# A change to a kernel

A Trainium2 kernel in raw Bass. Each change is traced through the code before it is run; then its result is given, and at the end why.

## The inputs

From the reference program:

~~~python
kernel_name = 'mk_gnn_preln_d2_gnn_r8_2fd842'
~~~

The reference program's inputs, by name, type and shape:

~~~text
x: float32 [6250, 128]
src: int32 [200000]
dst: int32 [200000]
edge_attr_128: float32 [200000, 128]
edge_weight: float32 [200000]
L0_gnn_W: float32 [128, 128]
L0_gnn_a: float32 [1, 256]
L1_gnn_W1: float32 [3, 128, 128]
L1_gnn_b1: float32 [3, 128]
L1_gnn_g_mlp: float32 [3, 128]
L1_gnn_be_mlp: float32 [3, 128]
L1_gnn_W2: float32 [3, 128, 128]
L1_gnn_b2: float32 [3, 128]
L1_gnn_g_out: float32 [3, 128]
L1_gnn_be_out: float32 [3, 128]
~~~

## The kernel

This version passes the check below. Parts that the changes do not touch are left out, as marked.

~~~python
from contextlib import ExitStack
import concourse.bass as bass
from concourse import mybir
ALU = mybir.AluOpType
ACT = mybir.ActivationFunctionType
# ... lines 6 to 11 stand in the diff
NODES = 6250
EDGES = 200000
LAYERS = 3
BLOCKS = -(-NODES // P)
LAST = NODES - (BLOCKS - 1) * P
COLS = BLOCKS * P
CHUNK = 512
CHUNKS = -(-COLS // CHUNK)
U = 11
GROUP = P * U
GROUPS = EDGES // GROUP
# ... lines 23 to 40 stand in the diff
        def sb(name, shape, dt=F32):
# ... lines 42 to 74 stand in the diff
        sum_idx = sb("sum_idx", [P, 2, U], I32)
        s_src = sb("s_src", [P, U])
        z = sb("z", [P, U])
# ... lines 78 to 80 left out
        s1 = sb("s1", [P, BLOCKS])
        stat = sb("stat", [P, 8, BLOCKS])
        ident = sb("ident", [P, P])
        lower = sb("lower", [P, P])
        iota_row = sb("iota_row", [P, P])
        iota_p = sb("iota_p", [P, 1])
        own_row = sb("own_row", [P, 1])
        shifts = sb("shifts", [P, MAX_WINDOWS + 1])
        dmax = sb("dmax", [P, GROUPS + 1])
        dneg = sb("dneg", [P, GROUPS + 1])
# ... lines 91 to 96 stand in the diff
        first_i = sb("first_i", [1, GROUPS + 1], I32)
        W_sb = sb("W_sb", [P, D])
        a_sb = sb("a_sb", [P, 2 * D])
        W1_sb = sb("W1_sb", [P, LAYERS, D])
        W2_sb = sb("W2_sb", [P, LAYERS, D])
        par = sb("par", [P, 6, LAYERS])
        bn = sb("bn", [P, CHUNKS, 6])
# ... lines 104 to 111 stand in the diff
        s_step = sem("vector_step")
        s_att_row, s_gin_row = sem("att_rows_stored"), [sem(f"gin_rows_stored{n}") for n in range(LAYERS)]
        s_extent, s_extents = sem("extents_by_partition"), sem("extents_of_groups")
        s_windows = sem("windows_listed")
        s_var, s_std = sem("variance_ready"), sem("deviation_ready")
        s_normed = [sem(f"normed{n}") for n in range(2)]
        TURNS = ["att_in", "gin_in"] + [f"gin_out{n}" for n in range(LAYERS)]
        s_turned = {t: sem(f"turned_{t}") for t in TURNS}
# ... lines 120 to 134 stand in the diff
        s_g = [[sem(f"gathered{n}{s}") for s in range(2)] for n in range(LAYERS)]
        s_idxs = [[sem(f"src_loaded{n}{s}") for s in range(2)] for n in range(LAYERS)]
        s_attr = [[sem(f"attr_loaded{n}{s}") for s in range(2)] for n in range(LAYERS)]
        s_raw = [[sem(f"message_summed{n}{s}") for s in range(2)] for n in range(LAYERS)]
        s_msg = [[sem(f"message_ready{n}{s}") for s in range(2)] for n in range(LAYERS)]
        s_free = [[sem(f"message_used{n}{s}") for s in range(2)] for n in range(LAYERS)]
# ... lines 141 to 164 stand in the diff
            return [(b, LAST if b == BLOCKS - 1 else P) for b in range(4 * c, min(4 * c + 4, BLOCKS))]
        @block.sync
        def _(sp):
            def store_rows(to, done):
                sp.dma_start(to[0:whole].rearrange("(b p) d -> p b d", p=P), by_block(flat[:, 0:whole])).then_inc(done, 16)
# ... lines 170 to 173 left out
            sp.dma_start(nodes[0:LAST, BLOCKS - 1, :], x[whole:NODES]).then_inc(s_nodes, 16)
            sp.dma_start(W_sb[:, :], W).then_inc(s_small, 16)
            sp.dma_start(a_sb[:, :], a[0].partition_broadcast(P)).then_inc(s_small, 16)
            sp.dma_start(W1_sb[:, :, :], W1.rearrange("l d n -> d l n")).then_inc(s_small, 16)
            sp.dma_start(W2_sb[:, :, :], W2.rearrange("l d n -> d l n")).then_inc(s_small, 16)
# ... lines 179 to 209 stand in the diff
                    sp.wait_ge(s_h_kept, CHUNKS)
                to = agg if n == 0 else work
                sp.dma_start(to[:, 0:BLOCKS * ROW].rearrange("p (b c) -> p b c", c=ROW),
                             t[0:COLS].rearrange("(b p) c -> p b c", p=P)).then_inc(s_table, 16)
            sp.wait_ge(s_normed[1], 1)
            store_rows(gin_rows[0], s_gin_row[0])
            for n in range(LAYERS):
# ... lines 217 to 228 left out
                to, done = (gin_rows[n + 1], s_gin_row[n + 1]) if n + 1 < LAYERS else (out, s_out)
# ... lines 230 to 234 left out
        def _(pool):
# ... lines 236 to 238 left out
            pool.affine_select(out=ident[:, :], in_=ident[:, :], compare_op=ALU.is_equal, fill=0.0,
                               base=0, pattern=[[-1, P]], channel_multiplier=1).then_inc(s_const, 1)
            pool.affine_select(out=lower[:, :], in_=lower[:, :], compare_op=ALU.is_gt, fill=0.0,
                               base=0, pattern=[[-1, P]], channel_multiplier=1).then_inc(s_const, 1)
# ... lines 243 to 246 left out
            pool.iota(own_row[:, :], [[1, 1]], base=NODES, channel_multiplier=1,
                      allow_small_or_imprecise_dtypes=True).then_inc(s_const, 1)
            pool.iota(shifts[:, :], [[WINDOW, MAX_WINDOWS + 1]], base=0, channel_multiplier=0,
                      allow_small_or_imprecise_dtypes=True).then_inc(s_const, 1)
# ... lines 251 to 292 stand in the diff
                    pool.wait_ge(s_idxs[n][slot], 16 * (i + 1))
                    pool.wait_ge(s_free[n][slot], i)
                    pool.wait_ge(s_gin_row[n], 32)
                    pool.sem_inc(s_pool, 1)
                    for k in range(u):
                        pool.indirect_dma_start(
                            out=gath[0:p, slot, k, 0:D], out_offset=None, in_=gin_rows[n],
                            in_offset=bass.IndirectOffsetOnAxis(ap=src_i[0:p, slot, k:k + 1], axis=0),
# ... lines 301 to 308 left out
        def _(act):
            def copy_turned(name, to):
                for c in range(CHUNKS):
                    act.wait_ge(s_turned[name], c + 1)
                    bank = 6 + c % 2
# ... lines 314 to 319 left out
            for c in range(CHUNKS):
                act.wait_ge(s_h, c + 1)
                nb = len(blocks_of(c))
                act.activation(att[:, 4 * c:4 * c + nb, 0:D],
                               ps[:, 4 + c % 2, 0:nb * D].rearrange("p (b d) -> p b d", d=D), ACT.Copy).then_inc(s_h_kept, 1)
            def attend(i, slot, p, u):
# ... lines 326 to 338 stand in the diff
                for slot in range(2):
                    attend(i, slot, P, U)
            attend(PAIRS, 0, TAIL, 1)
# ... lines 342 to 347 left out
            for n in range(LAYERS):
# ... lines 349 to 353 left out
                        messages(i, slot, P, U)
                messages(PAIRS, 0, TAIL, 1)
                for m in range(2):
# ... lines 357 to 373 stand in the diff
            def link(ins):
                steps[0] += 1
                ins.then_inc(s_step, 1)
                vec.wait_ge(s_step, steps[0])
            def spread(t, n):
                return t.unsqueeze(2).to_broadcast([P, BLOCKS, n])
            def norm(n):
# ... lines 381 to 390 left out
                vec.scalar_tensor_tensor(h3, h3, 0.0, spread(stat[:, 5, :], D), ALU.max, ALU.mult).then_inc(s_normed[n], 1)
            vec.memset(nodes[96:P, BLOCKS - 1, :], 0.0).then_inc(s_pad, 1)
            vec.memset(attr[:, 0, :, :], 0.0).then_inc(s_zero, 1)
# ... lines 394 to 416 stand in the diff
            vec.tensor_copy(count_i[:, :], win_f[:, 0, :])
# ... lines 418 to 424 stand in the diff
            vec.wait_ge(s_copied["att_in"], CHUNKS)
            h3 = att[:, :, 0:D]
            link(vec.tensor_tensor(prod, h3, a_sb[:, 0:D].unsqueeze(1).to_broadcast([P, BLOCKS, D]), ALU.mult))
# ... lines 428 to 488 stand in the diff
            s3 = sums.rearrange("p (b c) -> p b c", c=ROW)
            w3 = by_block(flat[:, 0:COLS])
            link(vec.tensor_scalar(stat[:, 0, :], s3[:, :, ONE], 0.0, None, ALU.is_equal))
# ... lines 492 to 498 left out
            vec.tensor_scalar(w3, s3[:, :, 0:D], 0.0, None, ALU.min).then_inc(s_min, 1)
            vec.scalar_tensor_tensor(nodes[:, :, :], s3[:, :, 0:D], 0.0, nodes[:, :, :], ALU.max, ALU.add).then_inc(s_resid, 1)
            vec.wait_ge(s_expm, 1)
            vec.wait_ge(s_resid, 1)
# ... lines 503 to 509 stand in the diff
                    vec.wait_ge(s_attr[n][slot], 16 * (i + 1))
                    vec.tensor_tensor(gath[0:p, slot, 0:u, 0:D], gath[0:p, slot, 0:u, 0:D], attr[0:p, slot, 0:u, :],
                                      ALU.add).then_inc(s_raw[n][slot], 1)
                    with vec.Fori(0, count) as w:
                        vec.scalar_tensor_tensor(
                            hot[0:p, 0:u, :], rel.unsqueeze(2).to_broadcast([p, u, WINDOW]), shifts[0:p, bass.ds(w, 1)],
                            iota_row[0:p, 0:WINDOW].unsqueeze(1).to_broadcast([p, u, WINDOW]),
# ... lines 517 to 528 stand in the diff
                        group(i, slot, P, U, listed(base_i, at, NODES - 1), listed(first_i, at, GROUPS * MAX_WINDOWS),
                              listed(count_i, at, MAX_WINDOWS), dst_rel[:, at, :].rearrange("p a k -> p (a k)"))
                at = slice(GROUPS, GROUPS + 1)
                group(PAIRS, 0, TAIL, 1, listed(base_i, at, NODES - 1), listed(first_i, at, GROUPS * MAX_WINDOWS),
                      listed(count_i, at, MAX_WINDOWS), dst_rel[0:TAIL, GROUPS, 0:1])
                for m in range(2):
# ... lines 535 to 550 stand in the diff
                    for b, size in blocks_of(c):
                        to = flat[0:size, b * D:(b + 1) * D]
                        of = ps[0:size, 6 + c % 2, (b % 4) * D:(b % 4 + 1) * D]
                        if n == LAYERS - 1:
                            ins = vec.tensor_tensor(to, of, nodes[0:size, b, :], ALU.add)
                        else:
                            ins = vec.tensor_copy(to, of)
                    ins.then_inc(s_copied[name], 1)
        @block.tensor
        def _(pe):
            def turn(name, of):
                for c in range(CHUNKS):
                    if c >= 2:
                        pe.wait_ge(s_copied[name], c - 1)
                    for b, size in blocks_of(c):
                        ins = of(b, size, ps[:, 6 + c % 2, (b % 4) * P:(b % 4 + 1) * P])
# ... lines 567 to 575 left out
            for c in range(CHUNKS):
# ... lines 577 to 579 left out
                for b, size in blocks_of(c):
                    ins = pe.matmul(ps[:, 4 + c % 2, (b % 4) * D:(b % 4 + 1) * D], agg[:, b * P:(b + 1) * P], W_sb[:, :],
                                    start=True, stop=True)
# ... lines 583 to 610 stand in the diff
                def group(i, slot, p, u, first, count):
                    with pe.Fori(0, count) as w:
                        pe.wait_ge(s_msg[n][slot], i + 1)
                        pe.wait_ge(s_hot[n], first + w)
                        pe.wait_ge(s_agg[n], first + w)
                        for k in range(u):
# ... lines 617 to 625 stand in the diff
                        group(i, slot, P, U, listed(first_i, at, GROUPS * MAX_WINDOWS), listed(count_i, at, MAX_WINDOWS))
                at = slice(GROUPS, GROUPS + 1)
                group(PAIRS, 0, TAIL, 1, listed(first_i, at, GROUPS * MAX_WINDOWS), listed(count_i, at, MAX_WINDOWS))
                pe.wait_ge(s_free[n][0], PAIRS + 1)
# ... lines 630 to 632 left out
                for m in range(2):
                    of, w_sb = (agg, W1_sb) if m == 0 else (flat, W2_sb)
# ... lines 635 to 646 stand in the diff
def kernel(**inputs):
    import numpy as _np
# ... lines 649 to 661 left out
~~~

## The check

Each version is built for the chip and then run in the instruction-level simulator with its race detector on. The run must end, and the outputs must be finite and agree with the reference within bounds. A version can fail by a data race, a semaphore race, a deadlock, NaN or inf, wrong values, a read of memory that it has not written, or a refusal by the build. The simulator fills memory that was never written with NaN and refuses most reads of bytes that still belong to an earlier tile. The race detector takes semaphore waits and drains, with what follows from them, as order. Queue order serves between TensorE's matmuls and transposes, except in the row-tile case below; on another engine it does not order a compute instruction's write after an earlier compute instruction's read, whatever the distance. It also counts as data races, when nothing orders them, two engines on one PSUM bank and 32-partition quadrant, reads included; two matmuls from different row tiles of one tiling mode into one bank and quadrant; and two Pool instructions in which different Q7 cores both read or both write the same 16 partitions, the cores being counted from each operand's start partition. A wait on an engine's compute instruction covers its earlier compute instructions. Most reads of SBUF or PSUM bytes last written under another tensor's name are refused, padding included.

## Change 1, to the kernel above

~~~diff
--- before.py
+++ after.py
@@ -6,6 +6,8 @@
 AX = mybir.AxisListType
 F32 = mybir.dt.float32
 I32 = mybir.dt.int32
+I16 = mybir.dt.int16
+BF16 = mybir.dt.bfloat16
 RED = bass.bass_isa.ReduceOp
 P = 128
 D = 128
@@ -23,18 +25,20 @@
 PAIRS = GROUPS // 2
 TAIL = EDGES - GROUPS * GROUP
 TAIL_AT = GROUPS * GROUP
-ROW = 136
+ROW = D + 2
 ONE, SCORE = D, D + 1
-TABLES = 3
+TABLES = 6
 ACC_ROWS = 50 * P
 ACC_CHUNK = 10
+ATT_ROWS = 50 * P
 WINDOW = 128
 MAX_WINDOWS = -(-NODES // WINDOW)
+LIST = 125
 AGG_COLS = 50 * ROW
 LN_EPS = 1e-05
 BN_EPS = 1e-05
 ALPHA = 0.2
-assert GROUPS % 2 == 0 and 0 < TAIL < P and AGG_COLS >= NODES + WINDOW and ACC_ROWS >= NODES + P
+assert EDGES % LIST == 0 and ATT_ROWS >= NODES + WINDOW and GROUPS % 2 == 0 and 0 < TAIL < P and AGG_COLS >= NODES + WINDOW and ACC_ROWS >= NODES + P
 def build(nc, x, src, dst, edge_attr, edge_weight, W, a, W1, b1, g_mlp, be_mlp, W2, b2, g_out, be_out, out):
     ctx = ExitStack()
     with ctx:
@@ -42,33 +46,39 @@
             return ctx.enter_context(nc.sbuf_tensor(name, shape, dt))
         def sem(name):
             return ctx.enter_context(nc.semaphore(name))
-        att_rows = nc.dram_tensor("att_rows", (COLS, ROW), F32).ap()
+        att_rows = nc.dram_tensor("att_rows", (ATT_ROWS, ROW), F32).ap()
         gin_rows = [nc.dram_tensor(f"gin_rows{n}", (NODES, D), F32).ap() for n in range(LAYERS)]
-        tables = [[nc.dram_tensor(f"sums_by_src{s}{j}", (ACC_ROWS, ROW), F32).ap() for j in range(TABLES)]
-                  for s in range(2)]
+        tables = [nc.dram_tensor(f"sums_by_src{j}", (ACC_ROWS, ROW), F32).ap() for j in range(TABLES)]
+        src_list = nc.dram_tensor("src_16_bits", (EDGES,), I16).ap()
+        dst_list = nc.dram_tensor("dst_16_bits", (EDGES,), I16).ap()
         agg = sb("agg", [P, AGG_COLS])
         nodes = sb("nodes", [P, BLOCKS, D])
         work = sb("work", [P, AGG_COLS])
         att = sb("att", [P, BLOCKS, ROW])
         gath = sb("gath", [P, 2, U, ROW])
         attr = sb("attr", [P, 2, U, D])
-        val = sb("val", [P, U, ROW])
+        val = gath[:, 0, :, :]
         sent = sb("sent", [P, 2, U, ROW])
-        srcb = sb("srcb", [P, 2, GROUP], I32)
-        lo = sb("lo", [P, GROUP], I32)
+        src_row = sb("src_row", [P, 2, GROUP], I16)
+        dst_row = sb("dst_row", [P, 2, GROUP], I16)
+        lo = sb("lo", [P, GROUP], I16)
         lo_hot = sb("lo_hot", [P, GROUP])
-        match = sb("match", [P, U, P])
-        masked = sb("masked", [P, U, P])
-        hot = masked
+        dst_hot = [sb(f"dst_hot{s}", [P, GROUP]) for s in range(2)]
+        hot = dst_hot[0][:, :].rearrange("p (k c) -> p k c", c=WINDOW)
+        window = sb("window", [P, 2, ROW])
+        match = sb("match", [P, 2, U, P])
+        earlier = sb("earlier", [P, U, P], BF16)
+        zeros = sb("zeros", [1, P + CHUNK], BF16)
         dst_rel = sb("dst_rel", [P, GROUPS + 1, U])
-        dst_all = srcb[:, :, :].rearrange("p s e -> p (s e)")[:, 0:(GROUPS + 1) * U].rearrange("p (g k) -> p g k", k=U)
+        src_all = gath[:, :, :, :].rearrange("p s k c -> p (s k c)").bitcast(I32)
+        dst_all = sent[:, :, :, :].rearrange("p s k c -> p (s k c)").bitcast(I32)
+        dst_cols = agg[:, 0:(GROUPS + 1) * U].bitcast(I32).rearrange("p (g k) -> p g k", k=U)
         src_i = sb("src_i", [P, 2, U], I32)
-        dst_i = sb("dst_i", [P, 2, U], I32)
         wgt = sb("wgt", [P, 2, U])
         src_f = sb("src_f", [P, U])
         hi = sb("hi", [P, U], I32)
-        hi_hot = sb("hi_hot", [P, U, BLOCKS])
-        hi_prod = sb("hi_prod", [P, U, BLOCKS])
+        hi_f = sb("hi_f", [P, U])
+        picked = sb("picked", [P, U, BLOCKS])
         rank = sb("rank", [P, U])
         to_own = sb("to_own", [P, U])
         moved = sb("moved", [P, U])
@@ -91,6 +101,9 @@
         gmax = sb("gmax", [P, GROUPS + 1])
         gneg = sb("gneg", [P, GROUPS + 1])
         win_f = sb("win_f", [1, 4, GROUPS + 1])
+        win_slot = sb("win_slot", [1, 4, GROUPS + 1])
+        base_p = sb("base_p", [P, GROUPS + 1])
+        slot_first_i = sb("slot_first_i", [1, GROUPS + 1], I32)
         base_i = sb("base_i", [1, GROUPS + 1], I32)
         span_i = sb("span_i", [1, GROUPS + 1], I32)
         count_i = sb("count_i", [1, GROUPS + 1], I32)
@@ -104,8 +117,22 @@
         bn_mv = sb("bn_mv", [P, 2])
         bn_t = sb("bn_t", [P, 6])
         ps = ctx.enter_context(nc.psum_tensor("ps", [P, 8, CHUNK], F32))
-        ps_score = ps[:, 0:2, :].rearrange("p b (k c) -> p (b k) c", c=64)
         PER = CHUNK // ROW
+        BANKS = -(-U // PER)
+        LEFT = (CHUNK - PER * ROW) // BLOCKS
+        def given(p, k):
+            return ps[0:p, k // PER, k % PER * ROW:(k % PER + 1) * ROW]
+        def summed(p, k):
+            return ps[0:p, BANKS + k // PER, k % PER * ROW:(k % PER + 1) * ROW]
+        def score_bank(k):
+            return min(k // LEFT, BANKS - 1)
+        def scores(p, k):
+            bank = score_bank(k)
+            at = (U - (BANKS - 1) * PER if bank == BANKS - 1 else PER) * ROW + (k - bank * LEFT) * BLOCKS
+            return ps[0:p, bank, at:at + BLOCKS]
+        def spans(u):
+            full = u // PER
+            return ([(0, full, PER)] if full else []) + ([(full, 1, u % PER)] if u % PER else [])
         flat = work[:, :]
         s_nodes, s_dsts, s_small = sem("nodes_loaded"), sem("dsts_loaded"), sem("weights_loaded")
         s_const, s_pad, s_zero, s_zeroed = sem("constants"), sem("nodes_padded"), sem("zeros_set"), sem("tables_zeroed")
@@ -120,15 +147,18 @@
         s_copied = {t: sem(f"turned_copied_{t}") for t in TURNS}
         s_h, s_h_kept, s_att_ready = sem("h_product"), sem("h_kept"), sem("att_ready")
         s_cols = [sem(f"edge_columns_loaded{s}") for s in range(2)]
+        s_lists, s_narrow, s_listed = sem("lists_loaded"), sem("lists_in_16_bits"), sem("lists_stored")
+        s_window = [sem(f"window_loaded{s}") for s in range(2)]
+        s_dsthot = [sem(f"dst_hot_ready{s}") for s in range(2)]
+        s_given = [sem(f"window_given{s}") for s in range(2)]
         s_srcf, s_hi, s_lo, s_lohot = sem("src_f_ready"), sem("hi_ready"), sem("lo_ready"), sem("lo_hot_ready")
-        s_match, s_masked, s_rank = sem("match_ready"), sem("masked_ready"), sem("rank_ready")
+        s_match, s_rank = sem("match_ready"), sem("rank_ready")
         s_own, s_moved, s_idx = sem("to_own_ready"), sem("moved_ready"), sem("sum_idx_ready")
-        s_hihot, s_hisel, s_score, s_ssrc = sem("hi_hot_ready"), sem("hi_prod_ready"), sem("scores_by_block"), sem("s_src_ready")
+        s_hif, s_score, s_ssrc = sem("hi_f_ready"), sem("scores_by_block"), sem("s_src_ready")
         s_z, s_zl, s_ez, s_e = sem("z_ready"), sem("leaky_ready"), sem("exp_ready"), sem("e_ready")
         s_val = [sem(f"val_ready{s}") for s in range(2)]
         s_sums, s_sent = sem("equal_sources_summed"), [sem(f"sent_ready{s}") for s in range(2)]
-        s_gath = [sem(f"att_gathered{s}") for s in range(2)]
-        s_added = [[sem(f"added_to_table{s}{j}") for j in range(TABLES)] for s in range(2)]
+        s_added = [sem(f"added_to_table{j}") for j in range(TABLES)]
         s_table, s_tabled = sem("table_loaded"), sem("table_summed")
         s_min, s_expm = sem("elu_min_ready"), sem("elu_exp_ready")
         s_resid = sem("residual_ready")
@@ -141,24 +171,28 @@
         s_hot = [sem(f"hot_ready{n}") for n in range(LAYERS)]
         s_win = [sem(f"window_summed{n}") for n in range(LAYERS)]
         s_agg = [sem(f"window_added{n}") for n in range(LAYERS)]
-        s_mm = [[sem(f"product{n}{m}") for m in range(2)] for n in range(LAYERS)]
-        s_mmk = [[sem(f"product_kept{n}{m}") for m in range(2)] for n in range(LAYERS)]
-        s_bnv = [[sem(f"bn_var{n}{m}") for m in range(2)] for n in range(LAYERS)]
-        s_bns = [[sem(f"bn_std{n}{m}") for m in range(2)] for n in range(LAYERS)]
-        s_bnp = [[sem(f"bn_scale{n}{m}") for m in range(2)] for n in range(LAYERS)]
-        s_act = [[sem(f"normed_kept{n}{m}") for m in range(2)] for n in range(LAYERS)]
+        s_mm = sem("product")
+        s_mmk = sem("product_kept")
+        s_bnv = sem("bn_var")
+        s_bns = sem("bn_std")
+        s_bnp = sem("bn_scale")
+        s_act = sem("normed_kept")
         s_out = sem("out_stored")
         s_pool = sem("pool_may_go")
         block = ctx.enter_context(nc.Block())
-        def column(i, n, u=U):
-            return n
         def edges(ap, i, slot):
             at = (2 * i + slot) * GROUP
             return ap[at:at + GROUP] if isinstance(i, int) else ap[bass.ds(at, GROUP)]
-        def adds_of(j, u=U):
-            return len(range(j, u, TABLES))
+        def adds(i, slot, k, j):
+            return 16 * (len(range(j, 2 * U, TABLES)) * i + len(range(j, U * slot + k, TABLES)))
+        def narrow(t):
+            return t[0:LIST, :, :].rearrange("p s e -> p (s e)")[:, 0:EDGES // LIST]
+        def window_at(base, w):
+            return nc.s_assert_within(base + w * WINDOW, 0, NODES - 1, skip_runtime_bounds_check_because="a window begins at a destination or before one")
         def by_block(t):
             return t.rearrange("p (b d) -> p b d", d=D)
+        def chunks_before(n, m):
+            return (2 * n + m) * CHUNKS
         def width(c):
             return min(CHUNK, NODES - c * CHUNK)
         def blocks_of(c):
@@ -179,31 +213,47 @@
             with nc.allow_non_contiguous_dma(reason="six small parameters by feature"):
                 for n, t in enumerate((b1, g_mlp, be_mlp, b2, g_out, be_out)):
                     sp.dma_start(par[:, n, :], t.rearrange("l d -> d l")).then_inc(s_small, 16)
-            sp.dma_start(dst_all[:, 0:GROUPS, :], dst[0:TAIL_AT].rearrange("(g p k) -> p g k", p=P, k=U)).then_inc(s_dsts, 16)
-            sp.dma_start(dst_all[0:TAIL, GROUPS, 0:1], dst[TAIL_AT:EDGES].rearrange("(p k) -> p k", k=1)).then_inc(s_dsts, 16)
+            sp.dma_start(src_all[0:LIST, 0:EDGES // LIST], src.rearrange("(p n) -> p n", p=LIST)).then_inc(s_lists, 16)
+            sp.dma_start(dst_all[0:LIST, 0:EDGES // LIST], dst.rearrange("(p n) -> p n", p=LIST)).then_inc(s_lists, 16)
+            sp.dma_start(dst_cols[:, 0:GROUPS, :], dst[0:TAIL_AT].rearrange("(g p k) -> p g k", p=P, k=U)).then_inc(s_dsts, 16)
+            sp.dma_start(dst_cols[0:TAIL, GROUPS, 0:1], dst[TAIL_AT:EDGES].rearrange("(p k) -> p k", k=1)).then_inc(s_dsts, 16)
             sp.wait_ge(s_zero, 1)
-            zeros = attr[:, 0, :, :].rearrange("p k d -> p (k d)")[:, 0:ACC_CHUNK * ROW]
-            for t in tables[0] + tables[1]:
+            none = attr[:, 0, :, :].rearrange("p k d -> p (k d)")[:, 0:ACC_CHUNK * ROW]
+            for t in tables:
                 v = t.rearrange("(p q r) c -> q p (r c)", p=P, r=ACC_CHUNK)
                 for q in range(ACC_ROWS // P // ACC_CHUNK):
-                    sp.dma_start(v[q], zeros).then_inc(s_zeroed, 16)
+                    sp.dma_start(v[q], none).then_inc(s_zeroed, 16)
+            sp.wait_ge(s_narrow, 2)
+            sp.dma_start(src_list.rearrange("(p n) -> p n", p=LIST), narrow(src_row)).then_inc(s_listed, 16)
+            sp.dma_start(dst_list.rearrange("(p n) -> p n", p=LIST), narrow(dst_row)).then_inc(s_listed, 16)
             sp.wait_ge(s_att_ready, 1)
-            sp.dma_start(att_rows.rearrange("(b p) c -> p b c", p=P), att[:, :, :]).then_inc(s_att_row, 16)
-            def load_columns(i, slot, p, u, part):
+            sp.dma_start(att_rows[0:COLS].rearrange("(b p) c -> p b c", p=P), att[:, :, :]).then_inc(s_att_row, 16)
+            sp.dma_start(att_rows[COLS:ATT_ROWS], none[:, 0:ROW]).then_inc(s_att_row, 16)
+            sp.wait_ge(s_listed, 32)
+            sp.wait_ge(s_att_row, 32)
+            sp.wait_ge(s_windows, 1)
+            def listed(t, g, most):
+                return sp.value_load(t[0:1, g], min_val=0, max_val=most)
+            def load_columns(i, slot, p, u, part, g):
                 sp.wait_ge(s_val[slot], i)
-                for to, of in ((src_i, src), (dst_i, dst), (wgt, edge_weight)):
+                for to, of in ((src_i, src), (wgt, edge_weight)):
                     sp.dma_start(to[0:p, slot, 0:u], part(of).rearrange("(p k) -> p k", k=u)).then_inc(s_cols[slot], 16)
-                sp.dma_start(srcb[:, slot, 0:p * u], part(src).partition_broadcast(P)).then_inc(s_cols[slot], 16)
+                for to, of in ((src_row, src_list), (dst_row, dst_list)):
+                    sp.dma_start(to[:, slot, 0:p * u], part(of).partition_broadcast(P)).then_inc(s_cols[slot], 16)
+                base, first, count = (listed(base_i, g, NODES - 1), listed(slot_first_i, g, GROUPS * MAX_WINDOWS),
+                                      listed(count_i, g, MAX_WINDOWS))
+                with sp.Fori(0, count) as w:
+                    sp.wait_ge(s_given[slot], first + w)
+                    sp.dma_start(window[:, slot, :], att_rows[bass.ds(window_at(base, w), WINDOW), :]).then_inc(s_window[slot], 16)
             for slot in range(2):
-                load_columns(0, slot, P, U, lambda of: edges(of, 0, slot))
+                load_columns(0, slot, P, U, lambda of: edges(of, 0, slot), slice(slot, slot + 1))
             with sp.Fori(1, PAIRS) as i:
                 for slot in range(2):
-                    load_columns(i, slot, P, U, lambda of: edges(of, i, slot))
-            load_columns(PAIRS, 0, TAIL, 1, lambda of: of[TAIL_AT:EDGES])
-            for s in range(2):
-                for j in range(TABLES):
-                    sp.wait_ge(s_added[s][j], 16 * (adds_of(j) * PAIRS + (1 if s == 0 and j == 0 else 0)))
-            for n, t in enumerate(tables[0] + tables[1]):
+                    load_columns(i, slot, P, U, lambda of: edges(of, i, slot), bass.ds(2 * i + slot, 1))
+            load_columns(PAIRS, 0, TAIL, 1, lambda of: of[TAIL_AT:EDGES], slice(GROUPS, GROUPS + 1))
+            for j in range(TABLES):
+                sp.wait_ge(s_added[j], adds(PAIRS, 0, 1, j))
+            for n, t in enumerate(tables):
                 if n >= 2:
                     sp.wait_ge(s_tabled, n - 1)
                 else:
@@ -251,42 +301,24 @@
             pool.wait_ge(s_extent, 1)
             pool.partition_all_reduce(gmax[:, :], dmax[:, :], P, RED.max).then_inc(s_extents, 1)
             pool.partition_all_reduce(gneg[:, :], dneg[:, :], P, RED.max).then_inc(s_extents, 1)
-            def gather(i, slot, p, u):
-                pool.wait_ge(s_cols[slot], 64 * (i + 1))
-                pool.wait_ge(s_val[slot], i)
-                pool.wait_ge(s_att_row, 16)
-                pool.sem_inc(s_pool, 1)
+            def add_sums(i, slot, p, u):
+                pool.wait_ge(s_sent[slot], BANKS * (i + 1))
+                pool.wait_ge(s_idx, 2 * i + slot + 1)
+                pool.wait_ge(s_zeroed, 16 * TABLES * (ACC_ROWS // P // ACC_CHUNK))
                 for k in range(u):
-                    pool.indirect_dma_start(
-                        out=gath[0:p, slot, k, :], out_offset=None, in_=att_rows,
-                        in_offset=bass.IndirectOffsetOnAxis(ap=dst_i[0:p, slot, k:k + 1], axis=0),
-                    ).then_inc(s_gath[slot], 16)
-            def add_sums(i, slot, p, u):
-                pool.wait_ge(s_sent[slot], 4 * (i + 1))
-                pool.wait_ge(s_idx, 2 * i + slot + 1)
-                for k in range(u):
-                    j = k % TABLES
-                    pool.wait_ge(s_added[slot][j], 16 * (adds_of(j) * i + k // TABLES))
-                    pool.wait_ge(s_zeroed, 16 * 2 * TABLES * (ACC_ROWS // P // ACC_CHUNK))
+                    j = (U * slot + k) % TABLES
+                    pool.wait_ge(s_added[j], adds(i, slot, k, j))
                     pool.sem_inc(s_pool, 1)
                     pool.indirect_dma_start(
-                        out=tables[slot][j],
+                        out=tables[j],
                         out_offset=bass.IndirectOffsetOnAxis(ap=sum_idx[0:p, slot, k:k + 1], axis=0),
                         in_=sent[0:p, slot, k, :], in_offset=None, compute_op=ALU.add,
-                    ).then_inc(s_added[slot][j], 16)
-            def turn_of(i):
-                gather(i, 1, P, U)
-                add_sums(i, 0, P, U)
-                gather(i + 1, 0, P, U)
-                add_sums(i, 1, P, U)
-            gather(0, 0, P, U)
-            turn_of(0)
-            with pool.Fori(1, PAIRS - 1) as i:
-                turn_of(i)
-            gather(PAIRS - 1, 1, P, U)
-            add_sums(PAIRS - 1, 0, P, U)
-            gather(PAIRS, 0, TAIL, 1)
-            add_sums(PAIRS - 1, 1, P, U)
+                    ).then_inc(s_added[j], 16)
+            for slot in range(2):
+                add_sums(0, slot, P, U)
+            with pool.Fori(1, PAIRS) as i:
+                for slot in range(2):
+                    add_sums(i, slot, P, U)
             add_sums(PAIRS, 0, TAIL, 1)
             for n in range(LAYERS):
                 def gather_group(i, slot, p, u):
@@ -326,13 +358,16 @@
                 act.wait_ge(s_zl, 2 * i + slot + 1)
                 act.activation(ez[0:p, 0:u], zl[0:p, 0:u], ACT.Exp, scale=-1.0).then_inc(s_ez, 1)
                 act.wait_ge(s_sums, 2 * i + slot + 1)
-                for j in range(TABLES):
-                    act.wait_ge(s_added[slot][j], 16 * adds_of(j) * i)
-                for b in range(4):
-                    lo_k, hi_k = PER * b, min(PER * b + PER, U)
-                    act.activation(sent[0:p, slot, lo_k:hi_k, :] if u == U else sent[0:p, slot, 0:1, b * 34:b * 34 + 34],
-                                   (ps[0:p, 2 + b, 0:(hi_k - lo_k) * ROW] if u == U else ps[0:p, 2, b * 34:b * 34 + 34])
-                                   .rearrange("p (k c) -> p k c", c=ROW if u == U else 34), ACT.Copy).then_inc(s_sent[slot], 1)
+                if not (isinstance(i, int) and i == 0):
+                    for j in range(TABLES):
+                        act.wait_ge(s_added[j], adds(i - 1, slot, U, j))
+                if u == U:
+                    for b in range(BANKS):
+                        k, n = PER * b, min(PER, U - PER * b)
+                        act.activation(sent[0:p, slot, k:k + n, :], ps[0:p, BANKS + b, 0:n * ROW].rearrange("p (k c) -> p k c", c=ROW),
+                                       ACT.Copy).then_inc(s_sent[slot], 1)
+                else:
+                    act.activation(sent[0:p, slot, 0, :], summed(p, 0), ACT.Copy).then_inc(s_sent[slot], BANKS)
             for slot in range(2):
                 attend(0, slot, P, U)
             with act.Fori(1, PAIRS) as i:
@@ -357,17 +392,17 @@
                     to = flat if m == 0 else agg
                     for c in range(CHUNKS):
                         w = width(c)
-                        act.wait_ge(s_mm[n][m], c + 1)
+                        act.wait_ge(s_mm, chunks_before(n, m) + c + 1)
                         act.activation(to[:, c * CHUNK:c * CHUNK + w], ps[:, 4 + c % 2, 0:w], ACT.Identity,
-                                       bias=par[:, 3 * m, n:n + 1]).then_inc(s_mmk[n][m], 1)
-                    act.wait_ge(s_bnv[n][m], 1)
-                    act.activation(bn_t[:, 1:2], bn_t[:, 0:1], ACT.Sqrt).then_inc(s_bns[n][m], 1)
-                    act.wait_ge(s_bnp[n][m], 1)
+                                       bias=par[:, 3 * m, n:n + 1]).then_inc(s_mmk, 1)
+                    act.wait_ge(s_bnv, 2 * n + m + 1)
+                    act.activation(bn_t[:, 1:2], bn_t[:, 0:1], ACT.Sqrt).then_inc(s_bns, 1)
+                    act.wait_ge(s_bnp, 2 * n + m + 1)
                     for c in range(CHUNKS):
                         w = width(c)
                         act.activation(to[:, c * CHUNK:c * CHUNK + w], to[:, c * CHUNK:c * CHUNK + w],
                                        ACT.Identity if m == 1 and n == LAYERS - 1 else ACT.Relu,
-                                       bias=bn_t[:, 5:6], scale=bn_t[:, 3:4]).then_inc(s_act[n][m], 1)
+                                       bias=bn_t[:, 5:6], scale=bn_t[:, 3:4]).then_inc(s_act, 1)
         @block.vector
         def _(vec):
             steps = [0]
@@ -394,23 +429,30 @@
             vec.memset(dmax[:, :], 0.0)
             vec.memset(dneg[:, :], -float(NODES))
             vec.memset(att[:, :, ONE:ROW], 0.0)
+            vec.memset(zeros[:, :], 0.0)
+            vec.memset(agg[:, NODES:AGG_COLS], 0.0)
             link(vec.memset(dst_rel[:, :, :], 0.0))
             link(vec.memset(att[:, :, ONE:ONE + 1], 1.0))
             vec.wait_ge(s_dsts, 32)
-            vec.tensor_copy(dst_rel[:, 0:GROUPS, :], dst_all[:, 0:GROUPS, :])
-            link(vec.tensor_copy(dst_rel[0:TAIL, GROUPS, 0:1], dst_all[0:TAIL, GROUPS, 0:1]))
+            vec.tensor_copy(dst_rel[:, 0:GROUPS, :], dst_cols[:, 0:GROUPS, :])
+            link(vec.tensor_copy(dst_rel[0:TAIL, GROUPS, 0:1], dst_cols[0:TAIL, GROUPS, 0:1]))
             vec.tensor_reduce(dmax[:, 0:GROUPS], dst_rel[:, 0:GROUPS, :], AX.X, ALU.max)
             vec.tensor_copy(dmax[0:TAIL, GROUPS:GROUPS + 1], dst_rel[0:TAIL, GROUPS, 0:1])
             link(vec.tensor_reduce(dneg[:, 0:GROUPS], dst_rel[:, 0:GROUPS, :], AX.X, ALU.min))
             vec.tensor_scalar(dneg[:, 0:GROUPS], dneg[:, 0:GROUPS], -1.0, None, ALU.mult)
             vec.tensor_scalar(dneg[0:TAIL, GROUPS:GROUPS + 1], dst_rel[0:TAIL, GROUPS, 0:1], -1.0, None,
                               ALU.mult).then_inc(s_extent, 1)
+            vec.wait_ge(s_lists, 32)
+            for to, of in ((src_row, src_all), (dst_row, dst_all)):
+                vec.tensor_copy(narrow(to), of[0:LIST, 0:EDGES // LIST]).then_inc(s_narrow, 1)
             vec.wait_ge(s_nodes, 32)
             norm(0)
             vec.wait_ge(s_extents, 2)
             link(vec.tensor_tensor(dst_rel[:, :, :], dst_rel[:, :, :],
                                    gneg[:, :].unsqueeze(2).to_broadcast([P, GROUPS + 1, U]), ALU.add))
             vec.tensor_scalar(base_i[:, :], gneg[0:1, :], -1.0, None, ALU.mult)
+            vec.wait_ge(s_const, 8)
+            vec.tensor_scalar(base_p[:, :], gneg[:, :], -1.0, iota_p[:, 0:1], ALU.mult, ALU.add)
             link(vec.tensor_tensor(span_i[:, :], gmax[0:1, :], gneg[0:1, :], ALU.add))
             link(vec.tensor_scalar(span_i[:, :], span_i[:, :], WINDOW.bit_length() - 1, None, ALU.logical_shift_right))
             link(vec.tensor_scalar(win_f[:, 0, :], span_i[:, :], 1.0, None, ALU.add))
@@ -418,7 +460,13 @@
             link(vec.memset(win_f[:, 1, :], 0.0))
             link(vec.tensor_tensor_scan(win_f[:, 2, :], win_f[:, 0, :], win_f[:, 1, :], 0.0, ALU.add, ALU.add))
             link(vec.tensor_tensor(win_f[:, 3, :], win_f[:, 2, :], win_f[:, 0, :], ALU.subtract))
-            vec.tensor_scalar(first_i[:, :], win_f[:, 3, :], 1.0, None, ALU.add).then_inc(s_windows, 1)
+            vec.tensor_scalar(first_i[:, :], win_f[:, 3, :], 1.0, None, ALU.add)
+            for slot in range(2):
+                of_slot = slice(slot, GROUPS + 1, 2)
+                counts = win_f[:, 0, of_slot]
+                link(vec.tensor_tensor_scan(win_slot[:, 0, of_slot], counts, win_f[:, 1, of_slot], 0.0, ALU.add, ALU.add))
+                link(vec.tensor_tensor(win_slot[:, 1, of_slot], win_slot[:, 0, of_slot], counts, ALU.subtract))
+            vec.tensor_scalar(slot_first_i[:, :], win_slot[:, 1, :], 1.0, None, ALU.add).then_inc(s_windows, 1)
             vec.wait_ge(s_small, 160)
             vec.wait_ge(s_h_kept, CHUNKS)
             prod = by_block(flat[:, 0:COLS])
@@ -428,61 +476,78 @@
             link(vec.tensor_reduce(s1[:, :], prod, AX.X, ALU.add))
             link(vec.tensor_tensor(prod, h3, a_sb[:, D:2 * D].unsqueeze(1).to_broadcast([P, BLOCKS, D]), ALU.mult))
             vec.tensor_reduce(att[:, :, SCORE], prod, AX.X, ALU.add).then_inc(s_att_ready, 1)
-            vec.wait_ge(s_const, 8)
-            def attend(i, slot, p, u):
+            vec.wait_ge(s_windows, 1)
+            def listed(t, g, most):
+                return vec.value_load(t[0:1, g], min_val=0, max_val=most)
+            def attend(i, slot, p, u, at):
                 g = 2 * i + slot
-                vec.wait_ge(s_cols[slot], 64 * (i + 1))
-                src_row = srcb[:, slot, 0:p * u]
-                src_kj = src_row.rearrange("p (j k) -> p k j", k=u)
+                first, count = listed(slot_first_i, at, GROUPS * MAX_WINDOWS), listed(count_i, at, MAX_WINDOWS)
+                with vec.Fori(0, count) as w:
+                    vec.wait_ge(s_cols[slot], 64 * (i + 1))
+                    vec.wait_ge(s_given[slot], first + w)
+                    vec.tensor_scalar(dst_hot[slot][:, 0:p * u], dst_row[:, slot, 0:p * u], shifts[:, bass.ds(w, 1)],
+                                      base_p[:, at], ALU.subtract, ALU.is_equal).then_inc(s_dsthot[slot], 1)
+                src_kj = src_row[0:p, slot, 0:p * u].rearrange("p (j k) -> p k j", k=u)
+                vec.tensor_scalar(lo[:, 0:p * u], src_row[:, slot, 0:p * u], P - 1, None, ALU.bitwise_and).then_inc(s_lo, 1)
                 vec.tensor_copy(src_f[0:p, 0:u], src_i[0:p, slot, 0:u]).then_inc(s_srcf, 1)
                 vec.tensor_scalar(hi[0:p, 0:u], src_i[0:p, slot, 0:u], 7, None, ALU.logical_shift_right).then_inc(s_hi, 1)
-                vec.tensor_scalar(lo[:, 0:p * u], src_row, P - 1, None, ALU.bitwise_and).then_inc(s_lo, 1)
                 vec.wait_ge(s_score, g)
                 vec.wait_ge(s_lo, g + 1)
                 vec.tensor_scalar(lo_hot[:, 0:p * u], lo[:, 0:p * u], iota_p[:, 0:1], None, ALU.is_equal).then_inc(s_lohot, 1)
-                vec.wait_ge(s_sums, g)
+                vec.wait_ge(s_hi, g + 1)
+                vec.tensor_copy(hi_f[0:p, 0:u], hi[0:p, 0:u]).then_inc(s_hif, 1)
+                if not (isinstance(i, int) and i == 0):
+                    vec.wait_ge(s_sums, g - 1)
                 vec.wait_ge(s_srcf, g + 1)
-                vec.tensor_tensor(match[0:p, 0:u, 0:p], src_kj[0:p], src_f[0:p, 0:u].unsqueeze(2).to_broadcast([p, u, p]),
+                vec.tensor_tensor(match[0:p, slot, 0:u, 0:p], src_kj, src_f[0:p, 0:u].unsqueeze(2).to_broadcast([p, u, p]),
                                   ALU.is_equal).then_inc(s_match, 1)
-                vec.wait_ge(s_match, g + 1)
-                vec.tensor_tensor(masked[0:p, 0:u, 0:p], match[0:p, 0:u, 0:p],
-                                  lower[0:p, 0:p].unsqueeze(1).to_broadcast([p, u, p]), ALU.mult).then_inc(s_masked, 1)
-                vec.wait_ge(s_masked, g + 1)
-                vec.tensor_reduce(rank[0:p, 0:u], masked[0:p, 0:u, 0:p], AX.X, ALU.add).then_inc(s_rank, 1)
+                for k in range(u):
+                    ins = vec.scalar_tensor_tensor(earlier[0:p, k, 0:p], src_kj[:, k, :], src_f[0:p, k:k + 1], lower[0:p, 0:p],
+                                                   ALU.is_equal, ALU.mult, accum_out=rank[0:p, k:k + 1])
+                ins.then_inc(s_rank, 1)
                 vec.tensor_scalar(to_own[0:p, 0:u], src_f[0:p, 0:u], -1.0, own_row[0:p, 0:1], ALU.mult, ALU.add).then_inc(s_own, 1)
+                vec.wait_ge(s_hif, g + 1)
+                vec.wait_ge(s_score, g + 1)
+                vec.wait_ge(s_given[slot], first + count)
+                for k in range(u):
+                    ins = vec.scalar_tensor_tensor(picked[0:p, k, :], iota_row[0:p, 0:BLOCKS], hi_f[0:p, k:k + 1], scores(p, k),
+                                                   ALU.is_equal, ALU.mult, accum_out=s_src[0:p, k:k + 1])
+                ins.then_inc(s_ssrc, 1)
                 vec.wait_ge(s_rank, g + 1)
                 vec.wait_ge(s_own, g + 1)
                 vec.scalar_tensor_tensor(moved[0:p, 0:u], rank[0:p, 0:u], 1.0, to_own[0:p, 0:u], ALU.min, ALU.mult).then_inc(s_moved, 1)
-                vec.wait_ge(s_moved, g + 1)
-                for j in range(TABLES):
-                    vec.wait_ge(s_added[slot][j], 16 * adds_of(j) * i)
-                vec.tensor_tensor(sum_idx[0:p, slot, 0:u], moved[0:p, 0:u], src_f[0:p, 0:u], ALU.add).then_inc(s_idx, 1)
-                vec.wait_ge(s_hi, g + 1)
-                vec.tensor_tensor(hi_hot[0:p, 0:u, :], iota_row[0:p, 0:BLOCKS].unsqueeze(1).to_broadcast([p, u, BLOCKS]),
-                                  hi[0:p, 0:u].unsqueeze(2).to_broadcast([p, u, BLOCKS]), ALU.is_equal).then_inc(s_hihot, 1)
-                vec.wait_ge(s_hihot, g + 1)
-                vec.wait_ge(s_score, g + 1)
-                vec.tensor_tensor(hi_prod[0:p, 0:u, :], hi_hot[0:p, 0:u, :], ps_score[0:p, 0:u, 0:BLOCKS], ALU.mult).then_inc(s_hisel, 1)
-                vec.wait_ge(s_hisel, g + 1)
-                vec.tensor_reduce(s_src[0:p, 0:u], hi_prod[0:p, 0:u, :], AX.X, ALU.add).then_inc(s_ssrc, 1)
+                def tiles(t, b, banks, n, bank=0):
+                    return t[0:p, b * PER:b * PER + banks * n].rearrange("p (b k) -> p b k", k=n)
+                def given_tiles(b, banks, n):
+                    return ps[0:p, b:b + banks, 0:n * ROW].rearrange("p b (k c) -> p b k c", c=ROW)
                 vec.wait_ge(s_ssrc, g + 1)
-                vec.wait_ge(s_gath[slot], 16 * (U * i + u))
-                vec.tensor_tensor(z[0:p, 0:u], s_src[0:p, 0:u], gath[0:p, slot, 0:u, SCORE], ALU.add).then_inc(s_z, 1)
+                for span in spans(u):
+                    ins = vec.tensor_tensor(tiles(z, *span), tiles(s_src, *span), given_tiles(*span)[:, :, :, SCORE], ALU.add)
+                ins.then_inc(s_z, 1)
                 vec.wait_ge(s_z, g + 1)
                 vec.scalar_tensor_tensor(zl[0:p, 0:u], z[0:p, 0:u], ALPHA, z[0:p, 0:u], ALU.mult, ALU.max).then_inc(s_zl, 1)
+                vec.wait_ge(s_moved, g + 1)
+                if not (isinstance(i, int) and i == 0):
+                    for j in range(TABLES):
+                        vec.wait_ge(s_added[j], adds(i - 1, slot, U, j))
+                vec.tensor_tensor(sum_idx[0:p, slot, 0:u], moved[0:p, 0:u], src_f[0:p, 0:u], ALU.add).then_inc(s_idx, 1)
                 vec.wait_ge(s_ez, g + 1)
                 vec.tensor_tensor(e[0:p, 0:u], ez[0:p, 0:u], wgt[0:p, slot, 0:u], ALU.mult).then_inc(s_e, 1)
+                vec.wait_ge(s_sums, g)
                 vec.wait_ge(s_e, g + 1)
-                vec.tensor_tensor(val[0:p, 0:u, :], gath[0:p, slot, 0:u, :],
-                                  e[0:p, 0:u].unsqueeze(2).to_broadcast([p, u, ROW]), ALU.mult).then_inc(s_val[slot], 1)
+                for span in spans(u):
+                    b, banks, n = span
+                    to = val[0:p, b * PER:b * PER + banks * n, :].rearrange("p (b k) c -> p b k c", k=n)
+                    ins = vec.tensor_tensor(to, given_tiles(*span), tiles(e, *span).unsqueeze(3).to_broadcast([p, banks, n, ROW]), ALU.mult)
+                ins.then_inc(s_val[slot], 1)
             for slot in range(2):
-                attend(0, slot, P, U)
+                attend(0, slot, P, U, slice(slot, slot + 1))
             with vec.Fori(1, PAIRS) as i:
                 for slot in range(2):
-                    attend(i, slot, P, U)
-            attend(PAIRS, 0, TAIL, 1)
+                    attend(i, slot, P, U, bass.ds(2 * i + slot, 1))
+            attend(PAIRS, 0, TAIL, 1, slice(GROUPS, GROUPS + 1))
             sums = agg[:, 0:BLOCKS * ROW]
-            for t in range(1, 2 * TABLES):
+            for t in range(1, TABLES):
                 vec.wait_ge(s_table, 16 * (t + 1))
                 vec.tensor_tensor(sums, sums, work[:, 0:BLOCKS * ROW], ALU.add).then_inc(s_tabled, 1)
                 vec.wait_ge(s_tabled, t)
@@ -503,7 +568,10 @@
             link(vec.scalar_tensor_tensor(nodes[:, :, :], w3, -1.0, nodes[:, :, :], ALU.add, ALU.add))
             norm(1)
             for n in range(LAYERS):
-                vec.wait_ge(s_copied["gin_in"] if n == 0 else s_act[n - 1][1], CHUNKS)
+                if n == 0:
+                    vec.wait_ge(s_copied["gin_in"], CHUNKS)
+                else:
+                    vec.wait_ge(s_act, chunks_before(n, 0))
                 vec.sem_inc(s_agg[n], 1)
                 def group(i, slot, p, u, base, first, count, rel):
                     vec.wait_ge(s_g[n][slot], 16 * (U * i + u))
@@ -517,12 +585,9 @@
                             ALU.subtract, ALU.is_equal).then_inc(s_hot[n], 1)
                         vec.wait_ge(s_win[n], first + w)
                         vec.wait_ge(s_agg[n], first + w)
-                        part = agg[:, bass.ds(nc.s_assert_within(base + w * WINDOW, 0, NODES - 1, skip_runtime_bounds_check_because="a window begins at a destination or before one"), WINDOW)]
+                        part = agg[:, bass.ds(window_at(base, w), WINDOW)]
                         vec.tensor_tensor(part, part, ps[:, 0, 0:WINDOW], ALU.add).then_inc(s_agg[n], 1)
                     vec.sem_inc(s_free[n][slot], 1)
-                def listed(t, g, most):
-                    return vec.value_load(t[0:1, g], min_val=0, max_val=most)
-                vec.wait_ge(s_windows, 1)
                 with vec.Fori(0, PAIRS) as i:
                     for slot in range(2):
                         at = bass.ds(2 * i + slot, 1)
@@ -535,16 +600,16 @@
                     to = flat if m == 0 else agg
                     for c in range(CHUNKS):
                         w = width(c)
-                        vec.wait_ge(s_mmk[n][m], c + 1)
+                        vec.wait_ge(s_mmk, chunks_before(n, m) + c + 1)
                         ins = vec.bn_stats(bn[:, c, :], to[:, c * CHUNK:c * CHUNK + w])
                     link(ins)
                     link(vec.bn_aggr(bn_mv[:, :], bn[:, :, :].rearrange("p c s -> p (c s)")))
-                    vec.tensor_scalar(bn_t[:, 0:1], bn_mv[:, 1:2], BN_EPS, None, ALU.add).then_inc(s_bnv[n][m], 1)
-                    vec.wait_ge(s_bns[n][m], 1)
+                    vec.tensor_scalar(bn_t[:, 0:1], bn_mv[:, 1:2], BN_EPS, None, ALU.add).then_inc(s_bnv, 1)
+                    vec.wait_ge(s_bns, 2 * n + m + 1)
                     link(vec.reciprocal(bn_t[:, 2:3], bn_t[:, 1:2]))
                     link(vec.tensor_tensor(bn_t[:, 3:4], bn_t[:, 2:3], par[:, 3 * m + 1, n:n + 1], ALU.mult))
                     link(vec.tensor_tensor(bn_t[:, 4:5], bn_mv[:, 0:1], bn_t[:, 3:4], ALU.mult))
-                    vec.tensor_tensor(bn_t[:, 5:6], par[:, 3 * m + 2, n:n + 1], bn_t[:, 4:5], ALU.subtract).then_inc(s_bnp[n][m], 1)
+                    vec.tensor_tensor(bn_t[:, 5:6], par[:, 3 * m + 2, n:n + 1], bn_t[:, 4:5], ALU.subtract).then_inc(s_bnp, 1)
                 name = f"gin_out{n}"
                 for c in range(CHUNKS):
                     vec.wait_ge(s_turned[name], c + 1)
@@ -583,28 +648,52 @@
                 ins.then_inc(s_h, 1)
             pe.wait_ge(s_att_ready, 1)
             pe.wait_ge(s_h_kept, CHUNKS)
-            def attend(i, slot, p, u):
+            pe.wait_ge(s_windows, 1)
+            def listed(t, g, most):
+                return pe.value_load(t[0:1, g], min_val=0, max_val=most)
+            for slot in range(2):
+                pe.sem_inc(s_given[slot], 1)
+            def give(i, slot, p, u, at):
                 g = 2 * i + slot
+                first, count = listed(slot_first_i, at, GROUPS * MAX_WINDOWS), listed(count_i, at, MAX_WINDOWS)
+                pe.wait_ge(s_val[1 - slot], i + slot)
+                for bank in range(-(-u // PER)):
+                    pe.matmul(ps[0:p, bank, :], zeros[:, 0:p], zeros[:, P:P + CHUNK], start=True, stop=False)
+                dst_kj = dst_hot[slot][:, 0:p * u].rearrange("p (j k) -> p k j", k=u)
+                with pe.Fori(0, count) as w:
+                    pe.wait_ge(s_dsthot[slot], first + w)
+                    pe.wait_ge(s_window[slot], 16 * (first + w))
+                    for k in range(u):
+                        ins = pe.matmul(given(p, k), dst_kj[:, k, :], window[:, slot, :], start=False, stop=False)
+                    ins.then_inc(s_given[slot], 1)
                 pe.wait_ge(s_lohot, g + 1)
-                pe.wait_ge(s_hisel, g)
                 hot_kj = lo_hot[:, 0:p * u].rearrange("p (j k) -> p k j", k=u)
                 for k in range(u):
-                    ins = pe.matmul(ps_score[0:p, k, 0:BLOCKS], hot_kj[:, k, :], s1[:, :], start=True, stop=True)
+                    ins = pe.matmul(scores(p, k), hot_kj[:, k, :], s1[:, :], start=False,
+                                    stop=(k == u - 1 or score_bank(k + 1) != score_bank(k)))
                 ins.then_inc(s_score, 1)
+            def sum_equal(i, slot, p, u):
                 pe.wait_ge(s_val[slot], i + 1)
-                pe.wait_ge(s_match, g + 1)
-                pe.wait_ge(s_sent[0], 4 * (i + slot))
-                pe.wait_ge(s_sent[1], 4 * i)
+                pe.wait_ge(s_match, 2 * i + slot + 1)
+                pe.wait_ge(s_sent[0], BANKS * (i + slot))
+                pe.wait_ge(s_sent[1], BANKS * i)
                 for k in range(u):
-                    at = (k % PER) * ROW
-                    ins = pe.matmul(ps[0:p, 2 + k // PER, at:at + ROW], match[0:p, k, 0:p], val[0:p, k, :], start=True, stop=True)
+                    ins = pe.matmul(summed(p, k), match[0:p, slot, k, 0:p], val[0:p, k, :], start=True, stop=True)
                 ins.then_inc(s_sums, 1)
-            for slot in range(2):
-                attend(0, slot, P, U)
-            with pe.Fori(1, PAIRS) as i:
-                for slot in range(2):
-                    attend(i, slot, P, U)
-            attend(PAIRS, 0, TAIL, 1)
+            def turn_of(i, at):
+                give(i, 1, P, U, at(1))
+                sum_equal(i, 0, P, U)
+                give(i + 1, 0, P, U, at(2))
+                sum_equal(i, 1, P, U)
+            give(0, 0, P, U, slice(0, 1))
+            turn_of(0, lambda n: slice(n, n + 1))
+            with pe.Fori(1, PAIRS - 1) as i:
+                turn_of(i, lambda n: bass.ds(2 * i + n, 1))
+            give(PAIRS - 1, 1, P, U, slice(GROUPS - 1, GROUPS))
+            sum_equal(PAIRS - 1, 0, P, U)
+            give(PAIRS, 0, TAIL, 1, slice(GROUPS, GROUPS + 1))
+            sum_equal(PAIRS - 1, 1, P, U)
+            sum_equal(PAIRS, 0, TAIL, 1)
             pe.wait_ge(s_normed[1], 1)
             turn("gin_in", to_features)
             for n in range(LAYERS):
@@ -617,9 +706,6 @@
                             ins = pe.matmul(ps[:, 0, 0:WINDOW], gath[0:p, slot, k, 0:D], hot[0:p, k, :],
                                             start=(k == 0), stop=(k == u - 1))
                         ins.then_inc(s_win[n], 1)
-                def listed(t, g, most):
-                    return pe.value_load(t[0:1, g], min_val=0, max_val=most)
-                pe.wait_ge(s_windows, 1)
                 with pe.Fori(0, PAIRS) as i:
                     for slot in range(2):
                         at = bass.ds(2 * i + slot, 1)
@@ -635,12 +721,12 @@
                     for c in range(CHUNKS):
                         w = width(c)
                         if m == 1:
-                            pe.wait_ge(s_act[n][0], c + 1)
+                            pe.wait_ge(s_act, chunks_before(n, 0) + c + 1)
                         if c >= 2:
-                            pe.wait_ge(s_mmk[n][m], c - 1)
+                            pe.wait_ge(s_mmk, chunks_before(n, m) + c - 1)
                         pe.matmul(ps[:, 4 + c % 2, 0:w], w_sb[:, n, :], of[:, c * CHUNK:c * CHUNK + w],
-                                  start=True, stop=True).then_inc(s_mm[n][m], 1)
-                pe.wait_ge(s_act[n][1], CHUNKS)
+                                  start=True, stop=True).then_inc(s_mm, 1)
+                pe.wait_ge(s_act, chunks_before(n, 1) + CHUNKS)
                 turn(f"gin_out{n}", to_nodes)
 _INS = ["x", "src", "dst", "edge_attr_128", "edge_weight", "L0_gnn_W", "L0_gnn_a", "L1_gnn_W1", "L1_gnn_b1",
         "L1_gnn_g_mlp", "L1_gnn_be_mlp", "L1_gnn_W2", "L1_gnn_b2", "L1_gnn_g_out", "L1_gnn_be_out"]
~~~

### Trace

1. Inventory, in diff order.
- Constants: ROW 136→130, TABLES 3→6, plus LIST=125, ATT_ROWS=6400, AGG_COLS=6500. PER=3.
- Buffers: `att_rows` has 6400 rows, there is one set of six tables, and 16-bit lists go in DRAM. `val` lies in `gath`, the list staging in `gath` and `sent`, `dst_cols` in `agg`, GIN's `hot` in `dst_hot[0]`. New: `window`, `earlier`, `zeros`, `hi_f`, `picked`, `win_slot`, `base_p`, `slot_first_i`.
- PSUM: given rows and scores in banks 0-3, sums in banks 4-7.
- Semaphores: window, dst_hot, given and list ones added; `s_added` per table; the GIN product and norm ones merged into counters.
- sync: list traffic, window loads. pool: gathers gone. act: new `sent` copies. vector: new `attend`. tensor: `give`, `sum_equal`, and a pipeline of one group's lead.

2. Space. Does SBUF still fit? Bytes per partition:
- agg 26000, nodes 25088, work 26000, att 25480: 102568.
- gath 11440, attr 11264, sent 11440: 136712.
- src_row and dst_row 11264, lo 2816, lo_hot 5632, dst_hot 11264: 167688.
- window 1040, match 11264, earlier 2816, zeros 1280, dst_rel 6292: 190380.
- Index columns 308, picked 2156, the small [P,U] tensors about 440 (three are left out, taken as 44 each): 193284.
- s1, stat, ident, lower, iota_row, iota_p, own_row, shifts 3508: 196792.
- Four extents 2288, win_f and win_slot 4576, six columns of 143 words 3432: 207088.
- Weights and norm scratch 5024: 212112.

The Trainium skill's SBUF page leaves 224−16, about 208 KiB, which is about 212,800. The margin is about 700 bytes. If every tensor were rounded to 32 bytes, about 624 more would go, leaving about 100. It fits on either count, but narrowly, and the unprinted lines and any constants of the builder are inside that margin.

3. PSUM layout. Three rows take 390 columns and LEFT=(512−390)//49=2. Scores 0-1, 2-3 and 4-5 lie in banks 0-2 at 390..487. Bank 3 has two rows (260 columns) and scores 6-10 at 260..504. Nothing overlaps. Sums end in bank 7.

4. Does accumulation hold? `zeros[:, 0:p]` × 512 zeros with `start=True` clears and then sets every bit of the bank, writing 0. All later matmuls use `start=False`, so each window adds to 0. The PSUM page states exactly that rule. No second start lands in banks 0-3 before the next group's. The operands of these matmuls all start at partition 0, so these matmuls share row 0 and are not two distinct row tiles of one mode. Stop is set at k=1,3,5,10, one per bank; in the tail at k=0.

5. Is the given bank reused too early? `give(i,slot)` waits `s_val[1 - slot]` ≥ i+slot. Group 0: 0. Group 1: s_val[0]≥1. Group 2: s_val[1]≥1. Group 142: s_val[1]≥71. Each is the preceding group's last vector read of banks 0-3. Vector reads them only after `s_score` ≥ g+1 and `s_given` ≥ first+count, and PE then works in banks 4-7. `sum_equal` of group 2 waits both sent counters at 4; group 3 waits 8 and 4. Act is therefore out of banks 4-7.

6. Window counters. `win_slot` scans columns 0,2..142 and 1,3..141, so all 143 columns are written. With counts 2 then 1 in slot 0, firsts are 1 and 3. Initial `sem_inc` makes given 1. w=0: load wait 1, dst_hot wait 1, PE waits dsthot 1 and window 16, given becomes 2. w=1 leaves 3, which is first+count and the next group's first. Only one window DMA per slot is in flight, so its 16-count is unambiguous.

7. Is the one-hot right? `(dst − 128w) == base + p`, from `base_p = −gneg + iota_p`. `s_const` ≥ 8 precedes it, and links follow before its use. `dst_kj[:, k, :]` gives edge j·u+k on output partition j, matching src_i's layout. Windows end at most at row 6249+128 < 6400; rows 6272-6399 are written from `none`, and 32 is awaited.

8. Lists. 200000/125=1600, within 2816 for narrow and 2860 for staging; 6249 fits I16. Stores are complete (`s_listed` 32) before rows are reloaded over `src_row`. Vector's reads of staging come before norm's links, so later `val` writes are ordered. Act's `sent` writes follow through att_ready, PE and sums. `dst_cols` takes agg columns 0..1572 and is consumed before norm(0), so before act fills agg. Table load now covers only 6370 columns while a GIN window can reach 6376: `vec.memset(agg[:, NODES:AGG_COLS], 0.0)` supplies those bytes under the same name.

9. Vector scratch on reuse. `lo_hot` waits s_score≥g. `match[slot]` waits s_sums≥g−1, covering group g−2. `val` waits s_sums≥g. `e` at g is written after `s_lo` ≥ g+1, a later vector instruction than val of g−1, so that read is covered. src_f, hi, rank, moved, z, zl likewise have a covering wait. `s_cols` 64 is four DMAs; the next load of a slot waits its `s_val`.

10. Tables. Per pair, counts are 4,4,4,4,3,3 = 22. Group (0,1), k=0 uses j=5 with wait 16·len(range(5,11,6))=16, satisfied by k=5 of slot 0. Group (1,0), k=0: j=0, wait 64. The end wait `adds(PAIRS,0,1,j)` adds the tail to j=0. Act and vector wait through group g−2 before rewriting `sent` and `sum_idx`. Own rows reach 6377 <6400.

11. Could the pipeline lock? Vector at g needs sums of g−1, issued after give(g), which needs only dst_hot(g), the windows and lo_hot(g), all earlier in vector's stream. Act at g needs sum(g), behind give(g+1), which needs vector to finish g; that needs `s_ez`, issued before act's sum wait. Vector g+1 reaches lo_hot without act. PE's order 0,1,S0,2,S1,… ends give141,S140,give142,S141,S142. No cycle appears. Tail: act adds BANKS=4 at once, meeting 4·72. The Trainium skill lists compute semaphores "by 1"; whether an increment of 4 is refused is not stated as a rule of the builder, so a small doubt remains.

12. Operands. `given_tiles` has three free dimensions, only one tensor input in PSUM, output in SBUF. Spans (0,3,3),(3,1,2) cover 11. `picked` reads one PSUM input and an fp32 pointer scalar. `earlier` is BF16 holding 0/1, while its accumulator `rank` is F32. lo stays I16 for both sides of the bitwise op.

13. Merged counters. chunks_before: (0,0)=0, (0,1)=13, (1,0)=26, (2,1)=65. Act alone increments s_mmk and s_act, PE alone s_mm. PE at m=1 starts after s_act 1 of m=0, hence after all 13 copies, freeing banks 4 and 5. Vector at n=1 waits 26. bnv waits run 1..6. All agree.

14. Weighing. No unordered access or wrong count was found. The riskiest new access is the overwrite of banks 0-3 by the zero matmul, closed by `pe.wait_ge(s_val[1 - slot], i + slot)`. What remains is a build refusal from the thin SBUF margin, or from register use or the increment of 4. The forecast is a pass.

Verdict before the run: it passes the check (chance of passing: 77 in 100).

### Result

The version passed the check.

## Why change 1 passed

A near version read memory that it had not written, or went out of bounds:

~~~text
RuntimeError: Attempt to read data for sbuf tensor agg (id: 6) accessed memory that's partially uninitialized
~~~

From that version to this one:

~~~diff
--- before.py
+++ after.py
@@ -431,4 +431,5 @@
             vec.memset(att[:, :, ONE:ROW], 0.0)
             vec.memset(zeros[:, :], 0.0)
+            vec.memset(agg[:, NODES:AGG_COLS], 0.0)
             link(vec.memset(dst_rel[:, :, :], 0.0))
             link(vec.memset(att[:, :, ONE:ONE + 1], 1.0))
~~~

The easiest place to break was the right-hand edge of `agg`. The change narrows `ROW` from 136 to 130. The table load `to[:, 0:BLOCKS * ROW]` therefore fills 49·130 = 6370 columns of `agg`, where the passing kernel filled 49·136 = 6664.

In the GIN layers, vector reads and rewrites `part = agg[:, bass.ds(window_at(base, w), WINDOW)]`. A window may begin as late as column 6249 and so end at column 6376. Columns 6370 to 6376 are then covered by no table load. The width of 136 covered them before.

`vec.memset(agg[:, NODES:AGG_COLS], 0.0)` writes columns 6250 to 6499 under the name `agg`, before any window is added. The near version differs by that line alone, and its run stopped on a read of `agg` that was "partially uninitialized". The message does not name the instruction; the window addition is the likely one, since it reads past 6370. The rule about unwritten bytes comes from the check and the message. The extra columns are padding beyond the 6250 nodes.

The other main risk, the zero matmul with `start=True` that reopens banks 0 to 3, is held by `pe.wait_ge(s_val[1 - slot], i + slot)`.

The trace in hindsight. The forecast was right. Step 8 decided the point that the near run exposes: it recounted 6370 loaded columns against a window reaching 6376 and named the memset as the writer. Step 14 ranked the zero matmul as riskiest instead, which steps 4 and 5 had closed.

One clause of step 11 is false, though its conclusion holds. It says that give(g) needs only dst_hot(g), the windows and lo_hot(g), all earlier in vector's stream. It also waits for `s_val` of group g−1, as step 5 says, and the windows are loaded by sync; that `s_val` is earlier in vector's stream, and sync's window loads wait on `s_given` and on `s_val` of earlier groups, so no cycle follows. Recounts agree: 212112 bytes and a margin of about 700, 22 additions per pair of groups, and 13 chunks per product.

The pass settles for the build and simulator the doubts over space, registers and the increment of `BANKS`; a chip run was not made. Step 2 guessed 44 bytes for each of three left-out tensors, and step 8 spoke of act filling `agg`, whose copy lines are left out.

To carry over. When a change narrows a row that sizes a load into a reused buffer, compare the loaded extent with the furthest column that a dynamic window can later read, and find who writes the difference under that name.
